# A change to a kernel

A Trainium2 kernel in raw Bass. Each change is traced through the code before it is run; then its result is given, and at the end why.

## The inputs

The reference program's inputs, by name, type and shape:

~~~text
L0_attn_x: float32 [8, 512, 128]
L0_attn_q_w: float32 [128, 128]
L0_attn_q_b: float32 [128]
L0_attn_k_w: float32 [128, 128]
L0_attn_k_b: float32 [128]
L0_attn_v_w: float32 [128, 128]
L0_attn_v_b: float32 [128]
L0_attn_conv_w: float32 [128, 1, 3]
L0_attn_conv_b: float32 [128]
L0_attn_out_w: float32 [128, 128]
L0_attn_out_b: float32 [128]
L0_ffn_Wg: float32 [128, 8]
L0_ffn_W1: float32 [8, 128, 512]
L0_ffn_b1: float32 [8, 512]
L0_ffn_W2: float32 [8, 512, 128]
L0_ffn_b2: float32 [8, 128]
L1_attn_qkv_w: float32 [384, 128]
L1_attn_qkv_b: float32 [384]
L1_attn_out_w: float32 [128, 128]
L1_attn_out_b: float32 [128]
L1_ffn_ln1_w: float32 [128]
L1_ffn_ln1_b: float32 [128]
L1_ffn_q_w: float32 [128, 128]
L1_ffn_q_b: float32 [128]
L1_ffn_k_w: float32 [128, 128]
L1_ffn_k_b: float32 [128]
L1_ffn_v_w: float32 [128, 128]
L1_ffn_v_b: float32 [128]
L1_ffn_o_w: float32 [128, 128]
L1_ffn_o_b: float32 [128]
L1_ffn_ln2_w: float32 [128]
L1_ffn_ln2_b: float32 [128]
L1_ffn_router_w: float32 [128, 16]
L1_ffn_fc1_w: float32 [16, 128, 512]
L1_ffn_fc1_b: float32 [16, 512]
L1_ffn_fc2_w: float32 [16, 512, 128]
L1_ffn_fc2_b: float32 [16, 128]
~~~

## The kernel

This version passes the check below. Parts that the changes do not touch are left out, as marked.

~~~python
from contextlib import ExitStack
import concourse.bass as bass
from concourse import mybir
P = 128
F32 = mybir.dt.float32
BF16 = mybir.dt.bfloat16
I32 = mybir.dt.int32
ALU = mybir.AluOpType
ACT = mybir.ActivationFunctionType
AX = mybir.AxisListType
B, S, C = 8, 512, 128
T = B * S
NT = T // P
TB = S // P
H, D = 16, 8
G = 4
HG = H // G
SCORE_SCALE = float(D) ** -0.5
EPS = 1e-5
# ... lines 20 to 34 stand in the diff
O_BANK = 6
MISC = 7
GT_BANKS, GL_BANK = (0, 6), 1
ROOT_SEED = 0x5F1FFFF9
# ... lines 39 to 41 left out
RING_E = 4
class Signal:
    def __init__(self, handle):
        self.h, self.base = handle, 0
    def at(self, n):
        return self.h, n + self.base
def broadcast_rows(ap, n):
    return ap.unsqueeze(1).to_broadcast([P, n, ap.shape[1]])
# ... lines 50 to 53 left out
class Chain:
    def __init__(self, eng, step):
        self.eng, self.step, self.n = eng, step, 0
    def link(self, ins):
        ins.then_inc(self.step.h, 1)
        self.n += 1
        self.eng.wait_ge(*self.step.at(self.n))
# ... lines 61 to 123 left out
def front_rows(eng, k, src, i):
    rows = k.xn[:, i * S:(i + 1) * S]
    normalise(eng, k, src, i, k.rstd, lambda t: rows[:, t * P:(t + 1) * P]).then_inc(k.sig.gx_ready.h, 1)
# ... lines 127 to 145 left out
def front_scores(nc, act, k, E, i, bank):
    s = k.sig
    act.wait_ge(*s.gl_full.at(i + 1))
    nc.scalar.activation(k.logits[:, i * (TB * E):(i + 1) * (TB * E)], k.PS[:, bank, 0:TB * E],
                         ACT.Copy).then_inc(s.gl_free.h, 1)
def store_rows(sp, k, i):
    s = k.sig
# ... lines 153 to 155 left out
def combine(nc, k, dve, dst, i, c):
    s = k.sig
    if c == 0:
        dve.wait_ge(*s.gathered[i].at(16 * 2))
    else:
        dve.wait_ge(*s.combined.at(2 * i + 1))
    for t in range(i * TB, (i + 1) * TB):
# ... lines 163 to 171 stand in the diff
                     k.y_rows[c * T + i * S:c * T + (i + 1) * S, :]
                     .rearrange("(t p) c -> p t c", p=P)).then_inc(k.sig.gathered[i].h, 16)
def front_counts(k):
    s = k.sig
    return {s.gx_ready: B, s.gT_full: B, s.gT_free: B, s.gl_full: B, s.gl_free: B}
def attention(nc, k, segments, front, E):
    s, PS = k.sig, k.PS
    seg = lambda b: segments[b // B]
    weights = lambda b: seg(b).w
    here = lambda tile, b: tile[:, (b % B) * S:(b % B + 1) * S]
    causal, conv = segments[0].causal, segments[0].w.conv_w is not None
    nk = S // 2 if conv else S
    KB = nk // P
# ... lines 185 to 192 stand in the diff
                  + [(kb, heads, S - kb * P) for kb in (2, 3) for heads in ((0, 2), (1, 3))])
        maxes = ([(3, (h,), 512) for h in (1, 0, 3, 2)] + [(2, (h,), 384) for h in (1, 0, 3, 2)]
                 + [(qb, heads, (qb + 1) * P) for qb in (1, 0) for heads in ((1, 3), (0, 2))])
        when = {"value_p": 2, "max_T": 2, "o_out": 2, "nm": 2, "o_T": 5, "value0": 8, "x_T": 5, "k": 8, "ctx_T": 8,
                "q": 11, "v": 11, "out": 11, "value1": 11, "moments": 4, "f_moments": 4, "f_T": 8, "f_l": 11,
                "late0": 0, "late2": 6, "late_root": 0}
        early, late = ((0,), (1,)), (2, 3)
    else:
        chunks = [(kb, (h,), 512) for kb in range(KB) for h in (0, 1, 2, 3)]
        maxes = [(qb, heads, nk) for qb in range(TB) for heads in ((1, 3), (0, 2))]
        when = {"value_p": 2, "max_T": 2, "o_out": 2, "nm": 2, "o_T": 4, "x_T": 5, "k": 5, "ctx_T": 5, "value0": 6,
                "q": 7, "v": 7, "out": 7, "moments": 3, "f_moments": 3, "f_T": 5, "f_l": 7,
                "late0": 0, "late2": 4, "late_root": 0}
        early, late = ((0,),), (1,)
    NCH, NMX = len(chunks), len(maxes)
    at = [sum(len(c[1]) * c[2] for c in chunks[:i]) for i in range(NCH)]
# ... lines 209 to 213 left out
    def order(u):
        b, g = u // G, u % G
        events = [("value_p", u - 1)] if u else []
        if u and u % 2 == 0:
            events += [("o_out", u // 2 - 1), ("o_T", u // 2 - 1)]
        if u + 1 < U:
            events += [("max_T", u + 1), ("nm", u + 1)]
        if g == 0 and b + 1 < NB:
# ... lines 222 to 231 stand in the diff
            events += [("f_moments", b - 1)]
        f = b - 3 - FIRST
        if f >= 0 and (g == 1 or b == NB - 1 and g > 1):
            events += [("f_T", b - 4 + g)]
        if f >= 0 and g == (1 if b == NB - 1 else 3):
            events += [("f_l", b - 3)]
        if b == NB - 1 and g > 1:
            events += [("f_l", b - 4 + g)]
        if g == 0 and b:
            events += [("ctx_T", b - 1)]
        if g == 1 and b:
            events += [("out", b - 1)]
        if g == 1 and b + 2 < NB:
            events += [("x_T", b + 2)]
        if g == 2 and b + 2 < NB:
            events += [("q", b + 2)]
# ... lines 248 to 257 left out
    ENTRY = ("x_T", "q", "k")
    with nc.Block() as block:
        @block.tensor
        def _(pe):
# ... lines 262 to 272 left out
            def max_tile(u, t):
                b, g = u // G, u % G
                qb, heads, n = maxes[t]
                half, bank = heads[0] % 2, MX_BANK + t % RING
                if t == 0:
                    pe.wait_ge(*s.qk_landed[g].at(64 * (b + 1)))
                if before(u, t, NMX) > 0:
                    pe.wait_ge(*s.max_taken.at(before(u, t, NMX)))
                rows = slice(half * HALF, half * HALF + KMAX)
                for i, h in enumerate(heads):
                    mm = pe.matmul(PS[:, bank, i * n:(i + 1) * n], k.qa[rows, b % 2, g, h // 2, qb * P:(qb + 1) * P],
                                   k.ka[rows, b % 2, g, h // 2, 0:n], start=True, stop=not causal)
                    if causal:
                        mm = mask(bank, (i + 1) * n - P, half, k.mask_q)
                mm.then_inc(s.max_full.h, 1)
            def max_transpose(u):
                pe.wait_ge(*s.max_taken.at((u + 1) * NMX))
                take_misc()
                pe.transpose(PS[0:16, MISC, 0:P], k.mx[:, u % 2, :], k.ident[:, :]).then_inc(s.mT_full.h, 1)
                misc[0] = (s.mT_free, u + 1)
            def project(name, b):
                if name == "x_T":
                    pe.wait_ge(*s.xa_ready.at(b + 1))
                    take_misc()
                    for t in range(TB):
                        mm = pe.transpose(PS[:, MISC, t * P:(t + 1) * P], k.xa[:, t, :], k.ident[:, :])
                    mm.then_inc(s.xT_full.h, 1)
                    misc[0] = (s.xT_free, b + 1)
                if name == "q":
                    pe.wait_ge(*s.xT_free.at(b + 1))
                    take_misc()
                    pe.matmul(PS[:, MISC, :], weights(b).wq, k.xnT[:, 1:S + 1], start=True, stop=True).then_inc(s.q_full.h, 1)
                    misc[0] = (s.q_free, b + 1)
                kv = k.xdT if conv else k.xnT[:, 1:S + 1]
                if name == "k":
                    if conv:
                        pe.wait_ge(*s.xd_ready.at(b + 1))
                    take_misc()
                    pe.matmul(PS[:, MISC, 0:nk], weights(b).wk, kv[:, 0:nk], start=True, stop=True).then_inc(s.k_full.h, 1)
                    misc[0] = (s.k_free, b + 1)
                if name == "v":
                    take_misc()
                    for t in range(KB):
                        mm = pe.matmul(PS[:, MISC, t * P:(t + 1) * P], kv[:, t * P:(t + 1) * P], weights(b).wv,
                                       start=True, stop=True)
                    mm.then_inc(s.v_full.h, 1)
                    misc[0] = (s.v_free, b + 1)
# ... lines 320 to 336 left out
            def tail(name, n):
# ... lines 338 to 365 left out
                if name == "f_l":
# ... lines 367 to 369 left out
                    front_logits(pe, k, front, E, MISC)
                    misc[0] = (s.gl_free, i + 1)
            def score_chunk(u, c):
                b, g = u // G, u % G
                kb, heads, n = chunks[c]
                half, bank = heads[0] % 2, SC_BANK + c % RING
# ... lines 376 to 380 left out
                rows = slice(half * HALF, half * HALF + KSC)
                for i, h in enumerate(heads):
                    mm = pe.matmul(PS[:, bank, i * n:(i + 1) * n], k.ka[rows, b % 2, g, h // 2, kb * P:(kb + 1) * P],
                                   k.qa[rows, b % 2, g, h // 2, q0:S], start=True, stop=not causal)
# ... lines 385 to 401 stand in the diff
                        score_chunk(u, n)
                    elif name == "max":
                        max_tile(u + 2, n)
                    elif name == "max_T":
                        max_transpose(n)
                    elif name == "value_p":
                        for kb in late:
                            values(n, kb)
                    elif name[:-1] == "value":
                        for kb in early[int(name[-1])]:
                            values(n, kb)
                    elif name in ("x_T", "q", "k", "v"):
                        project(name, n)
                    elif name in ("o_T", "ctx_T", "out", "f_T", "f_l"):
# ... lines 416 to 422 left out
        def _(act):
            def chunk(u, c):
                kb, heads, n = chunks[c]
# ... lines 426 to 431 left out
            def copy(name, n):
                if name == "x_T":
                    act.wait_ge(*s.xT_full.at(n + 1))
                    if n >= 1:
                        act.wait_ge(*s.v_full.at(n - 1) if n >= 2 else s.v_full.at(1))
                        act.wait_ge(*s.k_full.at(n))
                        if conv:
                            act.wait_ge(*s.xd_ready.at(n))
                    if weights(n).ln_w is not None:
                        nc.scalar.activation(k.xnT[:, 1:S + 1], PS[:, MISC, :], ACT.Identity, scale=weights(n).ln_w,
                                             bias=weights(n).ln_b).then_inc(s.xT_free.h, 1)
                    else:
                        nc.scalar.activation(k.xnT[:, 1:S + 1], PS[:, MISC, :], ACT.Copy).then_inc(s.xT_free.h, 1)
                if name == "q":
                    act.wait_ge(*s.q_full.at(n + 1))
                    if n >= 1:
                        act.wait_ge(*s.qp_ready.at(n))
                    nc.scalar.activation(k.q32, PS[:, MISC, :], ACT.Identity, bias=weights(n).qb).then_inc(s.q_free.h, 1)
                if name == "k":
                    act.wait_ge(*s.k_full.at(n + 1))
                    if n >= 1:
                        act.wait_ge(*s.kp_ready.at(n))
                    nc.scalar.activation(k.k32[:, 0:nk], PS[:, MISC, 0:nk], ACT.Identity, bias=weights(n).kb).then_inc(s.k_free.h, 1)
                if name == "nm":
                    act.wait_ge(*s.mT_full.at(n + 1))
                    if n >= 2:
                        act.wait_ge(*s.nm_ready.at(n - 1))
                    nc.scalar.activation(k.nm32[:, n % 2, 0, :], PS[0:16, MISC, 0:P], ACT.Copy,
                                         scale=-1.0).then_inc(s.mT_free.h, 1)
                if name == "o_out":
                    act.wait_ge(*s.pv_done.at(2 * n + 2))
                    if n >= 1:
                        act.wait_ge(*s.oT_full.at(n))
                    nc.scalar.activation(k.osb, PS[:, O_BANK, :], ACT.Copy).then_inc(s.o_free.h, 1)
                if name == "ctx_T":
                    act.wait_ge(*s.cT_full.at(n + 1))
                    if n >= 1:
                        act.wait_ge(*s.out_full.at(n))
                    nc.scalar.activation(k.ctxT, PS[:, MISC, :], ACT.Identity, bias=weights(n).vb).then_inc(s.cT_free.h, 1)
                if name == "f_T":
# ... lines 472 to 481 stand in the diff
                        chunk(u, n)
                    elif name in ("x_T", "q", "k", "nm", "o_out", "ctx_T", "f_T", "f_l"):
                        copy(name, n)
            copy("o_out", U // 2 - 1)
            for name in ("ctx_T", "f_T", "f_l"):
                copy(name, NB - 1)
        @block.vector
        def _(dve):
            chain = Chain(dve, s.ln_step)
            def entry(step, b):
                if step < 2:
                    combine(nc, k, dve, seg(b).src, b, step)
                else:
                    if b in LATE_ENTRY.values():
                        dve.wait_ge(*s.late_combined.at(b - min(LATE_ENTRY.values()) + 1))
                    else:
                        dve.wait_ge(*s.combined.at(2 * b + 2))
                    chain.link(moments(nc, k, chain, seg(b).src, b))
            def entry_deviations(group):
                first, n = ENTRY_GROUPS[group]
                deviations(nc, k, chain, columns(first, n), seg(0).twice).then_inc(s.st_ready.h, 1)
            def enter(group):
                first, n = ENTRY_GROUPS[group]
                for b in range(first, first + n):
                    for step in range(3):
                        entry(step, b)
                entry_deviations(group)
            def later_moments(b):
                dve.wait_ge(*s.res_done.at(b - B + 1))
                moments(nc, k, chain, seg(b).src, b % B).then_inc(s.mo_ready.h, 1)
                dve.wait_ge(*s.mo_ready.at(b - B + 1))
# ... lines 513 to 515 left out
            def norm(b):
                dve.wait_ge(*s.st_ready.at(entered(b)))
                if b >= 1:
                    dve.wait_ge(*s.xT_full.at(b))
                src, dst, twice = seg(b).src, seg(b).dst, seg(b).twice
                normalise(nc.vector, k, src, b, k.rstd2 if twice else k.rstd,
                          lambda t: k.xa[:, t, :]).then_inc(s.xa_ready.h, 1)
                if twice:
                    normalise(nc.vector, k, src, b, k.rstd,
                              lambda t: here(dst, b)[:, t * P:(t + 1) * P]).then_inc(s.base_ready.h, 1)
            def convolve(b):
                dve.wait_ge(*s.xT_free.at(b + 1))
                if b >= 1:
                    dve.wait_ge(*s.v_full.at(b))
                    dve.wait_ge(*s.k_full.at(b))
                    dve.wait_ge(*s.xd_ready.at(b))
                tap = lambda j: k.xnT[:, j:j + S].rearrange("p (t two) -> p t two", two=2)[:, :, 0]
                w = weights(b)
                nc.vector.tensor_scalar(k.cv[:, 0, :], tap(1), w.conv_w[:, 1:2], w.conv_b,
                                        ALU.mult, ALU.add).then_inc(s.cv_step.h, 1)
                dve.wait_ge(*s.cv_step.at(2 * b + 1))
                nc.vector.scalar_tensor_tensor(k.cv[:, 1, :], tap(0), w.conv_w[:, 0:1], k.cv[:, 0, :],
                                               ALU.mult, ALU.add).then_inc(s.cv_step.h, 1)
                dve.wait_ge(*s.cv_step.at(2 * b + 2))
                nc.vector.scalar_tensor_tensor(k.xdT, tap(2), w.conv_w[:, 2:3], k.cv[:, 1, :],
                                               ALU.mult, ALU.add).then_inc(s.xd_ready.h, 1)
# ... lines 542 to 547 left out
            def max_tile(u, t):
                qb, heads, n = maxes[t]
                dve.wait_ge(*s.max_full.at(u * NMX + t + 1))
                if t == 0 and u >= 2:
                    dve.wait_ge(*s.mT_full.at(u - 1))
                out = k.mx[:, u % 2, :].rearrange("p (f s q) -> p f s q", f=2, q=TB)[:, heads[0] % 2,
                                                                                  heads[0] // 2:heads[-1] // 2 + 1, qb]
                nc.vector.tensor_reduce(out, PS[:, MX_BANK + t % RING, 0:len(heads) * n]
                                        .rearrange("p (h n) -> p h n", n=n), AX.X, ALU.max).then_inc(s.max_taken.h, 1)
            def tail(name, n):
                if name == "o_T":
# ... lines 559 to 561 left out
                    nc.vector.reciprocal(k.rec[:, :, :], o_T[:, :, 2 * D:2 * D + 2]).then_inc(s.rec_done.h, 1)
# ... lines 563 to 565 left out
                    nc.vector.tensor_tensor(k.ctx[:, :, pair * 64:pair * 64 + 64].rearrange("p q (h n d) -> p q h n d", h=HG, n=2),
                                            o_T[:, :, 0:2 * D].rearrange("p (q h) (n d) -> p q h n d", h=HG, d=D),
                                            k.rec[:, :, :].rearrange("p (q h) n -> p q h n", h=HG).unsqueeze(4)
                                            .to_broadcast([P, TB, HG, 2, D]), ALU.mult).then_inc(s.oT_free.h, 1)
# ... lines 570 to 575 left out
            def split_first_keys():
                full, n = k.k32[:, 0:nk], nk
                dve.wait_ge(*s.k_free.at(1))
                hi, mid, lo = (k.parts[:, 1, j, 0:n] for j in range(3))
                nc.vector.tensor_copy(hi, full).then_inc(s.sk_step.h, 1)
                dve.wait_ge(*s.sk_step.at(1))
                nc.vector.tensor_tensor(k.restk[:, 0:n], full, hi, ALU.subtract).then_inc(s.sk_step.h, 1)
                dve.wait_ge(*s.sk_step.at(2))
                nc.vector.tensor_copy(mid, k.restk[:, 0:n]).then_inc(s.sk_step.h, 1)
                dve.wait_ge(*s.sk_step.at(3))
                nc.vector.tensor_tensor(lo, k.restk[:, 0:n], mid, ALU.subtract).then_inc(s.kp_ready.h, 1)
            enter(0)
            norm(0)
# ... lines 589 to 603 stand in the diff
                        convolve(n)
                    elif name == "v":
                        value_rows(n)
                    elif name == "max":
                        max_tile(u + 2, n)
                    elif name in ("o_T", "out"):
                        tail(name, n)
                    elif name == "late2":
                        entry(2, n)
                    elif name == "late_root":
                        entry_deviations(n)
                    elif name == "moments":
                        later_moments(n)
                    elif name == "f_moments":
# ... lines 618 to 622 left out
            dve.wait_ge(*s.gx_ready.at(B - 1))
# ... lines 624 to 626 left out
        def _(pool):
            def split(side, b):
                full, n = (k.q32, S) if side == 0 else (k.k32[:, 0:nk], nk)
                pool.wait_ge(*(s.q_free if side == 0 else s.k_free).at(b + 1))
                if b >= 1:
                    pool.wait_ge(*(s.q_written if side == 0 else s.k_written).at(16 * WRITES * b))
                n_before = 2 * b + side - (b >= 1)
                hi, mid, lo = (k.parts[:, side, j, 0:n] for j in range(3))
                pool.tensor_copy(hi, full).then_inc(s.sp_hi.h, 1)
                pool.wait_ge(*s.sp_hi.at(n_before + 1))
                pool.tensor_tensor(k.rest[:, 0:n], full, hi, ALU.subtract).then_inc(s.sp_rest.h, 1)
                pool.wait_ge(*s.sp_rest.at(n_before + 1))
                pool.tensor_copy(mid, k.rest[:, 0:n]).then_inc(s.sp_mid.h, 1)
                pool.wait_ge(*s.sp_mid.at(n_before + 1))
                done = s.qp_ready if side == 0 else s.kp_ready
                pool.tensor_tensor(lo, k.rest[:, 0:n], mid, ALU.subtract).then_inc(done.h, 1)
                pool.wait_ge(*done.at(b + 1))
            def spread(b, g):
# ... lines 645 to 649 left out
                pool.tensor_copy(k.vs[:, g, 0:KB, :, n * D:(n + 1) * D], k.vst[:, 0:KB, pair * 64:pair * 64 + 64]
                                 .rearrange("p t (h n d) -> p t h n d", h=HG, n=2)[:, :, :, n, :]).then_inc(s.vs_ready.h, 1)
            def max_split(u):
                b, g = u // G, u % G
                pool.wait_ge(*s.mT_free.at(u + 1))
                if u >= 2:
                    pool.wait_ge(*s.m_landed[(u - 2) % G].at(48 * ((u - 2) // G + 1)))
                full, rest = k.nm32[:, u % 2, 0, :], k.nm32[:, u % 2, 1, :]
                hi, mid, lo = (k.nm[:, u % 2, j, :] for j in range(3))
                pool.tensor_copy(hi, full).then_inc(s.nm_hi.h, 1)
                pool.wait_ge(*s.nm_hi.at(u + 1))
                pool.tensor_tensor(rest, full, hi, ALU.subtract).then_inc(s.nm_rest.h, 1)
                pool.wait_ge(*s.nm_rest.at(u + 1))
                pool.tensor_copy(mid, rest).then_inc(s.nm_mid.h, 1)
                pool.wait_ge(*s.nm_mid.at(u + 1))
                pool.tensor_tensor(lo, rest, mid, ALU.subtract).then_inc(s.nm_ready.h, 1)
            def norm(b):
                if b < B:
                    pool.wait_ge(*s.st_ready.at(entered(b)))
                pool.wait_ge(*s.xT_full.at(b))
                src, dst, twice, i = seg(b).src, seg(b).dst, seg(b).twice, b % B
                if twice:
                    normalise(pool, k, src, i, k.rstd, lambda t: here(dst, b)[:, t * P:(t + 1) * P])
                normalise(pool, k, src, i, k.rstd2 if twice else k.rstd,
                          lambda t: k.xa[:, t, :]).then_inc(s.xa_ready.h, 1)
            def later_deviations(first, n):
                pool.wait_ge(*s.mo_ready.at(first - B + n))
# ... lines 677 to 686 left out
            def add_results(b):
                four = lambda tile: here(tile, b).rearrange("p (t c) -> p t c", c=C)
                pool.wait_ge(*s.gathered[b].at(16 * 2))
                for c in range(2):
                    rows, gates = four(k.back[c]), k.rv[:, 4 + c, columns(b)].unsqueeze(2).to_broadcast([P, TB, C])
                    steps.link(pool.tensor_tensor(rows, rows, gates, ALU.mult))
                    last = pool.tensor_tensor(four(seg(b).src), four(seg(b).src), rows, ALU.add)
                    if c == 0:
                        steps.link(last)
                last.then_inc(s.late_combined.h, 1)
            steps = Chain(pool, s.pl_step)
            split(0, 0)
# ... lines 699 to 712 stand in the diff
                    spread(b + 1, g - 1)
                f = b - 1 - FIRST
                if g == 2 and f >= 0:
                    if f == B - 2:
                        front_deviations(b - 1, 1)
                    elif f % 2:
                        front_deviations(b - 2, 2)
                    if f != B - 2 and f:
                        next_rows(b - 2)
                if g == 2 and f == B - 2:
                    next_rows(b - 2)
                    next_rows(b - 1)
                if u in LATE_ENTRY:
                    add_results(LATE_ENTRY[u])
                if g == 1 and b + 3 < NB and b % 4 == 1 and b + 3 >= B:
                    later_deviations(b + 3, 4)
                if b + 2 < NB:
                    if g == 0:
                        norm(b + 2)
                    if g == 1:
                        add_bias(b + 2)
                    if g == 3:
                        split(0, b + 2)
                        split(1, b + 2)
            k.pool_steps = steps.n
# ... lines 738 to 760 stand in the diff
                b, g = u // G, u % G
                sp.wait_ge(*s.nm_ready.at(u + 1))
                for j in range(3):
# ... lines 764 to 776 stand in the diff
            load(0, 1)
# ... lines 778 to 783 stand in the diff
                if u + 1 < U:
                    put_max(u + 1)
                if g == 0 and b + 1 < NB:
# ... lines 787 to 794 stand in the diff
                    write_parts(b + 2, 0)
            for i in range(B - 3, B):
                store_rows(sp, k, i)
    counts = {
        s.ln_step: k.entry_steps, s.pl_step: k.pool_steps, s.st_ready: len(ENTRY_GROUPS), s.mo_ready: NB - B, s.fm_ready: B - 1,
        s.steps_landed: 32, s.base_ready: 2 * seg(0).twice, s.combined: 2 * (B - len(LATE_ENTRY)), s.late_combined: len(LATE_ENTRY), s.xn_stored: 16 * B,
        s.xa_ready: NB, s.ob_added: NB, s.xT_full: NB, s.xT_free: NB, s.q_full: NB,
        s.q_free: NB, s.k_full: NB, s.k_free: NB, s.v_full: NB, s.v_free: NB, s.cT_full: NB, s.cT_free: NB,
        s.out_full: NB, s.res_done: NB, s.max_full: U * NMX, s.max_taken: U * NMX,
        s.mT_full: U, s.mT_free: U, s.nm_hi: U, s.nm_rest: U, s.nm_mid: U, s.nm_ready: U, s.pv_done: U, s.o_free: U // 2,
        s.oT_full: U // 2, s.oT_free: U // 2, s.rec_done: U // 2, s.vs_ready: U, s.sc_full: U * NCH, s.pt_ready: U * NCH,
        s.sp_hi: 2 * NB - 1, s.sp_rest: 2 * NB - 1, s.sp_mid: 2 * NB - 1, s.qp_ready: NB, s.kp_ready: NB, s.sk_step: 3,
        s.q_written: 16 * WRITES * NB, s.k_written: 16 * WRITES * NB,
    }
    if conv:
# ... lines 810 to 815 left out
def moe(nc, k, w, src, dst, E, capacity, gate_scale, renorm, src_scale):
    s, PS = k.sig, k.PS
    ST = capacity // P
# ... lines 819 to 827 left out
    with nc.Block() as block:
        @block.tensor
        def _(pe):
# ... lines 831 to 850 left out
            def rows_T(e):
                par, ring = e % 2, e % RING_E
                pe.wait_ge(*s.xe_landed[ring].at(16 * ST * (e // RING_E + 1)))
# ... lines 854 to 894 left out
        def _(act):
            act.wait_ge(*s.diff_ready.at(1))
            nc.scalar.activation(k.ra[:, 0:NE], k.ra[:, 0:NE], ACT.Exp).then_inc(s.exp_ready.h, 1)
            act.wait_ge(*s.diff_ready.at(2))
            nc.scalar.activation(k.rv[:, 6, :], k.rv[:, 6, :], ACT.Exp).then_inc(s.exp_ready.h, 1)
# ... lines 900 to 907 left out
        def _(dve):
# ... lines 909 to 994 left out
            def rows(e):
# ... lines 996 to 1008 left out
            def result(e):
                ring = e % RING_E
                dve.wait_ge(*s.y_full.at(e + 1))
                if e >= RING_E:
                    dve.wait_ge(*s.y_stored[ring].at(16 * ST * (e // RING_E)))
# ... lines 1014 to 1025 left out
        def _(pool):
            def fetch(e):
                for t in range(ST):
                    n = e * ST + t
                    pool.indirect_dma_start(k.xe[e % RING_E][:, t, :], None, k.xn_dram[:, :],
                                            bass.IndirectOffsetOnAxis(k.idx[:, 0, n:n + 1], 0),
                                            bounds_check=T - 1, oob_is_err=False).then_inc(s.xe_landed[e % RING_E].h, 16)
            def deliver(e):
                pool.wait_ge(*s.y_ready.at(e + 1))
                for t in range(ST):
                    n = e * ST + t
                    pool.indirect_dma_start(k.y_rows[:, :], bass.IndirectOffsetOnAxis(k.idx[:, 1, n:n + 1], 0),
                                            k.ys[e % RING_E][:, t, :], None, bounds_check=2 * T - 1,
                                            oob_is_err=False).then_inc(s.y_stored[e % RING_E].h, 16)
# ... lines 1040 to 1043 left out
            for e in range(E):
                if e + AHEAD < E:
# ... lines 1046 to 1050 left out
        def _(sp):
            def load_weights(j, par):
                e = 2 * j + par
                if not (isinstance(j, int) and j < 1):
                    sp.wait_ge(*s.yT_full.at(e - 1))
                sp.dma_start(k.w1[:, par, :], w.w1[bass.ds(e * C, C), :]).then_inc(s.w1_landed[par].h, 16)
                sp.dma_start(k.w2[:, par, :, :], w.w2[bass.ds(e * FH, FH), :].rearrange("(f p) c -> p f c", p=P))\
# ... lines 1058 to 1063 stand in the diff
        s.h_full: FC * E, s.act_done: FC * E, s.yT_full: E, s.yT_free: E, s.y_full: E, s.y_ready: E,
    }
    for group in (s.w1_landed, s.w2_landed):
        counts |= {x: 16 * PAIRS for x in group}
    for group in (s.xe_landed, s.y_stored):
        counts |= {x: 16 * ST * (E // RING_E) for x in group}
    for signal, n in counts.items():
        signal.base += n
class Signals:
    def __init__(self, new):
# ... lines 1074 to 1078 left out
        self.x_landed = [new(f"x_landed{i}") for i in range(B)]
# ... lines 1080 to 1090 left out
        self.sp_hi, self.sp_rest, self.sp_mid = new("sp_hi"), new("sp_rest"), new("sp_mid")
        self.sk_step = new("sk_step")
# ... lines 1093 to 1124 left out
        self.y_stored = [new(f"y_stored{i}") for i in range(RING_E)]
# ... lines 1126 to 1132 left out
def program(nc, a, out):
    ctx = ExitStack()
    with ctx:
        def sb(name, shape, dt=F32):
            return ctx.enter_context(nc.sbuf_tensor(name, [P] + shape, dt))
        k = Buffers()
        k.sig = Signals(lambda name: Signal(ctx.enter_context(nc.semaphore(name))))
# ... lines 1140 to 1143 left out
        s_ident = ctx.enter_context(nc.semaphore("ident_made"))
        s_vs = ctx.enter_context(nc.semaphore("vs_zeroed"))
        s_down = ctx.enter_context(nc.semaphore("down_made"))
        s_fill = ctx.enter_context(nc.semaphore("const_filled"))
        s_mask = ctx.enter_context(nc.semaphore("masks_made"))
        s_ones, s_steps = ctx.enter_context(nc.semaphore("ones_set")), ctx.enter_context(nc.semaphore("steps_made"))
# ... lines 1150 to 1154 left out
        k.ident, k.identh = sb("ident", [P]), sb("identh", [2, P], BF16)
        k.mask_q, k.mask_k = sb("mask_q", [2, P], BF16), sb("mask_k", [2, P], BF16)
        k.q_steps, k.k_steps = sb("q_steps", [2, S], BF16)[0:TB], sb("k_steps", [S], BF16)[0:TB]
        k.tri, k.onesb, k.ones_t = sb("tri", [P], BF16), sb("onesb", [P], BF16), sb("ones_t", [NT])
        down_i = sb("down_i", [16], I32)
        down8, down16 = sb("down8", [8]), sb("down16", [16])
        k.xa, k.st, k.mv = sb("xa", [TB, C]), sb("st", [TB * 6]), sb("mv", [NT, 2])
        k.dev, k.tmp, k.rstd, k.rstd2 = sb("dev", [4 * TB]), sb("tmp", [4 * TB]), sb("rstd", [NT]), sb("rstd2", [NT])
        k.pdev, k.ptmp = sb("pdev", [4 * TB]), sb("ptmp", [4 * TB])
        k.xnT = sb("xnT", [S + 2])
        k.xdT = sb("xdT", [S // 2])[:, :]
        k.cv = sb("cv", [2, S // 2])
        k.q32, k.k32 = sb("q32", [S])[:, :], sb("k32", [S])
        k.rest, k.restk = sb("rest", [S]), sb("restk", [S])
        k.parts = sb("parts", [2, 3, S], BF16)
        k.vst = sb("vst", [TB, C])
        k.vs = sb("vs", [G, TB, HG, 32])
        k.qa, k.ka = sb("qa", [2, G, 2, S], BF16), sb("ka", [2, G, 2, S], BF16)
        k.mx = sb("mx", [2, 16])
# ... lines 1174 to 1179 stand in the diff
        k.pt = sb("pt", [2, 5120])
        k.at_rank = k.pt[:, :, :].bitcast(BF16)[:, :, 0:NT * P]
        k.back = (k.xn, hid)
        k.rows_back = lambda c, t: k.back[c][:, t * C:(t + 1) * C]
        k.logits, k.ra, k.rb, k.rc, k.rd = (sb(f"r{i}", [NT * 16]) for i in range(5))
        k.onehot = sb("onehot", [2, NT * 16], BF16)
        k.rv, k.before, k.idx = sb("rv", [10, NT]), sb("before", [16]), sb("idx", [2, 64], I32)
        k.xfT = k.rd
        k.count, k.lane, k.row_high = sb("count", [P]), sb("lane", [1]), sb("row_high", [2, NT], BF16)
        count_i, lane_i, high_i = sb("count_i", [P], I32), sb("lane_i", [1], I32), sb("high_i", [2 * NT], I32)
        k.in_tile = k.xn[:, :].bitcast(BF16).rearrange("p (c n) -> p c n", c=2)
        part = lambda i, n=1: k.pt[:, :, i * S:(i + n) * S]
        k.hT = part(0, FC).rearrange("p e (f n) -> p e f n", f=FC)
        k.w2 = part(4).rearrange("p e (f c) -> p e f c", f=FC)
        rows = lambda i: [part(i)[:, e, :].rearrange("p (t c) -> p t c", c=C) for e in range(2)]
# ... lines 1195 to 1202 stand in the diff
        loads = []
        def weight(name, src, n=C):
            tile = sb(name, [n])
            loads.append((tile[:, :], src))
# ... lines 1207 to 1244 left out
        with nc.Block() as block:
            @block.sync
            def _(sp):
                for i in range(B):
                    sp.dma_start(x[:, i * S:(i + 1) * S].rearrange("p (t c) -> p t c", c=C),
                                 a["x"][i].rearrange("(t p) c -> p t c", p=P)).then_inc(k.sig.x_landed[i].h, 16)
                sp.wait_ge(s_zero, 1)
                for half in range(2):
                    n = ROWS_Y // 2
                    sp.dma_start(k.y_rows[half * n:(half + 1) * n, :].rearrange("(p r) c -> p (r c)", p=P),
# ... lines 1255 to 1261 stand in the diff
                    sp.dma_start(k.ka[row:row + TB, :, :, :, :].rearrange("r b g s t -> r (b g s) t"),
                                 k.k_steps[:, :].unsqueeze(1).to_broadcast([TB, 4 * G, S])).then_inc(s_rows, 16)
                sp.wait_ge(k.zeroed, 32)
                sp.wait_ge(s_rows, 32)
            @block.tensor
            def _(pe):
                pe.wait_ge(s_ident, 1)
                pe.wait_ge(s_gate, 16)
                for i in range(B):
                    pe.wait_ge(*k.sig.gx_ready.at(i + 1))
                    if i >= 2:
                        pe.wait_ge(*k.sig.gT_free.at(i - 1))
                    front_transposes(pe, k, i, GT_BANKS[i % 2])
                    pe.wait_ge(*k.sig.gT_free.at(i + 1))
                    if i >= 1:
                        pe.wait_ge(*k.sig.gl_free.at(i))
                    front_logits(pe, k, ffn0, 8, GL_BANK)
            @block.scalar
            def _(act):
# ... lines 1281 to 1286 left out
                for i in range(B):
# ... lines 1288 to 1291 left out
            def _(dve):
                chain = Chain(dve, k.sig.ln_step)
                nc.vector.memset(hid[:, :], 0.0).then_inc(s_zero, 1)
                for i in range(B):
                    dve.wait_ge(*k.sig.x_landed[i].at(16))
                    chain.link(moments(nc, k, chain, x, i))
# ... lines 1298 to 1305 stand in the diff
                dve.wait_ge(s_vs, 1)
                for n in range(2):
                    nc.vector.memset(k.vs[:, n::2, :, :, 2 * D + n:2 * D + n + 1], 1.0)
                dve.wait_ge(s_down, 2)
                nc.vector.tensor_copy(k.count[:, :], count_i[:, :])
# ... lines 1311 to 1315 left out
            def _(pool):
                pool.memset(k.ident[:, :], 0.0).then_inc(s_fill, 1)
                pool.wait_ge(s_fill, 1)
                pool.affine_select(out=k.ident[:, :], in_=k.ident[:, :], compare_op=ALU.not_equal, fill=1.0, base=0,
                                   pattern=[[-1, P]], channel_multiplier=1).then_inc(s_ident, 1)
                pool.iota(down_i[:, :], pattern=[[-1, 16]], base=16, channel_multiplier=0).then_inc(s_down, 1)
                pool.iota(count_i[:, :], pattern=[[1, P]], base=0, channel_multiplier=0)
                pool.iota(lane_i[:, :], pattern=[[0, 1]], base=0, channel_multiplier=1)
                pool.iota(high_i[:, :], pattern=[[P, 2 * NT]], base=-2 * T, channel_multiplier=0).then_inc(s_down, 1)
# ... lines 1325 to 1331 left out
                pool.memset(k.tri[:, :], 1.0).then_inc(s_fill, 1)
                pool.wait_ge(s_fill, 2)
                for half in range(2):
                    if half:
                        pool.wait_ge(s_mask, 1)
                    for j in range(2):
                        at = lambda m: m[half * HALF:(half + 1) * HALF, j, :]
                        row = HALF * j
                        pool.affine_select(out=at(k.identh), in_=at(k.identh), compare_op=ALU.not_equal, fill=1.0,
                                           base=row, pattern=[[-1, P]], channel_multiplier=1)
                        pool.affine_select(out=at(k.mask_q), in_=at(k.mask_q), compare_op=ALU.is_ge, fill=MASKED,
                                           base=row, pattern=[[-1, P]], channel_multiplier=1)
                        ins = pool.affine_select(out=at(k.mask_k), in_=at(k.mask_k), compare_op=ALU.is_ge, fill=MASKED,
                                                 base=-row, pattern=[[1, P]], channel_multiplier=-1)
                    ins.then_inc(s_mask, 1)
                pool.wait_ge(s_mask, 2)
                for table, first in ((k.q_steps[:, 1, :], 0), (k.k_steps[:, :], HALF)):
                    pool.affine_select(out=table, in_=table, compare_op=ALU.is_ge, fill=0.0, base=-first,
                                       pattern=[[1, S]], channel_multiplier=-P).then_inc(s_steps, 1)
                pool.wait_ge(s_steps, 2)
                for table, first in ((k.q_steps[:, 1, :], 0), (k.k_steps[:, :], HALF)):
                    ins = pool.affine_select(out=table, in_=table, compare_op=ALU.is_ge, fill=0.0, base=first + HALF - 1,
# ... lines 1354 to 1360 stand in the diff
        def experts0():
            moe(nc, k, ffn0, x, x, 8, 256, 0.5, ("add", 1e-9), 0.0)
        def experts1():
# ... lines 1364 to 1373 left out
        with nc.Block() as block:
            @block.vector
            def _(dve):
                for i in range(B):
                    for c in range(2):
# ... lines 1379 to 1386 stand in the diff
                    sp.dma_start(out[i].rearrange("(t p) c -> p t c", p=P),
                                 x[:, i * S:(i + 1) * S].rearrange("p (t c) -> p t c", c=C)).then_inc(s_out, 16)
                sp.wait_ge(s_out, 16 * B)
# ... lines 1390 to 1420 left out
~~~

## The check

Each version is built for the chip and then run in the instruction-level simulator with its race detector on. The run must end, and the outputs must be finite and agree with the reference within bounds. A version can fail by a data race, a semaphore race, a deadlock, NaN or inf, wrong values, a read of memory that it has not written, or a refusal by the build. The simulator fills memory that was never written with NaN and refuses most reads of bytes that still belong to an earlier tile.

## Change 1, to the kernel above

~~~diff
--- before.py
+++ after.py
@@ -20,15 +20,15 @@
 MASKED = -1e30
 FH = 512
 FC = FH // P
-Q_PARTS = (0, 0, 1, 0, 2, 1)
-K_PARTS = (0, 1, 0, 2, 0, 1)
-NPROD = len(Q_PARTS)
+NPROD = 6
+Q_ROWS = (slice(0, 6, 2), slice(1, 6, 4), slice(3, 4))
+K_ROWS = (slice(3, 6), slice(1, 3), slice(0, 1))
 ROWS = NPROD * D
 HALF = P // 2
 KMAX = ROWS + TB
 MROW = KMAX
 KSC = MROW + 3
-WRITES = NPROD
+WRITES = 3
 SC_BANK = 0
 MX_BANK = 3
 RING = 3
@@ -163,9 +163,6 @@
         ins = nc.vector.scalar_tensor_tensor(dst[:, t * P:(t + 1) * P], k.rows_back(c, t), k.rv[:, 4 + c, t:t + 1],
                                              dst[:, t * P:(t + 1) * P], ALU.mult, ALU.add)
     ins.then_inc(s.combined.h, 1)
-def results_stored(sp, k):
-    for ring in range(RING_E):
-        sp.wait_ge(*k.sig.y_stored[ring].at(0))
 def load_results(sp, k, i):
     for c in range(2):
         sp.dma_start(k.back[c][:, i * S:(i + 1) * S].rearrange("p (t c) -> p t c", c=C),
@@ -185,8 +182,9 @@
     NB = B * len(segments)
     U = 4 * NB
     FIRST = NB - B
-    ENTRY_GROUPS = ((0, 1), (1, 1), (2, 2), (4, 4))
-    LATE_ENTRY = {1: 4, 2: 5, 5: 6, 6: 7}
+    ENTRY_GROUPS = ((0, 1), (1, 1), (2, 1), (3, 1), (4, 2), (6, 2))
+    LATE_ENTRY = {-1: 2, 1: 3, 2: 4, 5: 5, 6: 6, 9: 7}
+    LATE_ROOT = {3: 3, 7: 4, 11: 5}
     entered = lambda b: sum(first <= b for first, n in ENTRY_GROUPS)
     if causal:
         chunks = ([(0, (h,), 512) for h in (0, 1, 2, 3)] + [(1, (h,), 384) for h in (0, 1, 2, 3)]
@@ -222,10 +220,10 @@
             events += [("v", b + 1)]
         if u in LATE_ENTRY:
             events += [("late0", LATE_ENTRY[u])]
-        if u - 1 in LATE_ENTRY:
+        if u - 1 in LATE_ENTRY and u:
             events += [("late2", LATE_ENTRY[u - 1])]
-        if u == max(LATE_ENTRY) + 2:
-            events += [("late_root", 3)]
+        if u in LATE_ROOT:
+            events += [("late_root", LATE_ROOT[u])]
         if g == 3 and B <= b + 7 < NB:
             events += [("moments", b + 7)]
         if g == 2 and b - 1 >= FIRST:
@@ -385,17 +383,17 @@
                     if causal:
                         mm = mask(bank, i * n, half, k.mask_k)
                 mm.then_inc(s.sc_full.h, 1)
-            for b in range(2):
-                for name in ENTRY:
-                    project(name, b)
-                if b == 0:
-                    project("v", b)
+            for name in ENTRY + ("v",):
+                project(name, 0)
             pe.wait_ge(*s.steps_landed.at(32))
-            for u in range(2):
-                for t in range(NMX):
-                    max_tile(u, t)
-                if u == 0:
-                    max_transpose(u)
+            for t in range(NMX):
+                max_tile(0, t)
+            max_transpose(0)
+            for t in range(NMX):
+                max_tile(1, t)
+                if t in (2, 5):
+                    project(ENTRY[t // 3], 1)
+            project("k", 1)
             for u in range(U):
                 for name, n in order(u):
                     if name == "score":
@@ -472,10 +470,12 @@
                     front_columns(nc, act, k, front, n - FIRST, MISC)
                 if name == "f_l":
                     front_scores(nc, act, k, E, n - FIRST, MISC)
-            for b in range(2):
-                for name in ENTRY:
-                    copy(name, b)
+            nc.scalar.activation(k.spare[:, 0:1], k.ident[:, 0:1], ACT.Exp)
+            for name in ENTRY:
+                copy(name, 0)
             copy("nm", 0)
+            for name in ENTRY:
+                copy(name, 1)
             for u in range(U):
                 for name, n in order(u):
                     if name == "score":
@@ -589,15 +589,17 @@
             enter(1)
             if conv:
                 convolve(0)
-            norm(1)
             split_first_keys()
             value_rows(0)
-            if conv:
-                convolve(1)
-            enter(2)
-            for u in range(2):
-                for t in range(NMX):
-                    max_tile(u, t)
+            norm(1)
+            for t in range(NMX):
+                max_tile(0, t)
+            for t in range(NMX):
+                max_tile(1, t)
+                if t == 5 and conv:
+                    convolve(1)
+            entry(2, 2)
+            entry_deviations(2)
             for u in range(U):
                 for name, n in order(u):
                     if name == "x_T" and conv:
@@ -699,14 +701,16 @@
             for g in range(G):
                 spread(0, g)
             add_bias(0)
+            add_results(LATE_ENTRY[-1])
+            max_split(0)
             add_bias(1)
             split(0, 1)
-            max_split(0)
-            split(1, 1)
             for u in range(U):
                 b, g = u // G, u % G
                 if u + 1 < U:
                     max_split(u + 1)
+                if u == 0:
+                    split(1, 1)
                 if g == 0 and b >= 1:
                     spread(b, 3)
                 if g >= 1 and b + 1 < NB:
@@ -738,23 +742,30 @@
         @block.sync
         def _(sp):
             def write_parts(b, side):
-                parts, n, scratch = ((Q_PARTS, S, k.q_dram), (K_PARTS, nk, k.k_dram))[side]
+                where, n, scratch = ((Q_ROWS, S, k.q_dram), (K_ROWS, nk, k.k_dram))[side]
                 ready, written = ((s.qp_ready, s.q_written), (s.kp_ready, s.k_written))[side]
                 if b >= 2:
                     for g in range(G):
                         sp.wait_ge(*s.qk_landed[g].at(64 * (b - 1)))
-                sp.wait_ge(*ready.at(b + 1))
-                for r, part in enumerate(parts):
-                    sp.dma_start(scratch[b % 2, r, :, :, 0:n].rearrange("d h t -> h d t"),
-                                 k.parts[:, side, part, 0:n]).then_inc(written.h, 16)
+                n_before = 2 * b + side - (b >= 1)
+                for part, rows in enumerate(where):
+                    if part == 2:
+                        sp.wait_ge(*ready.at(b + 1))
+                    elif b == 0 and side == 1:
+                        sp.wait_ge(*s.sk_step.at((1, 3)[part]))
+                    else:
+                        sp.wait_ge(*(s.sp_hi, s.sp_mid)[part].at(n_before + 1))
+                    count = len(range(rows.start, rows.stop, rows.step or 1))
+                    sp.dma_start(scratch[b % 2, :, :, rows, 0:n].rearrange("h d r t -> (h d) r t"),
+                                 k.parts[:, side, part, 0:n].unsqueeze(1).to_broadcast([P, count, n])).then_inc(written.h, 16)
             def load(b, g):
                 if b >= 2:
                     sp.wait_ge(*s.sc_full.at((4 * (b - 2) + g + 1) * NCH))
                 for arr, scratch, written, n in ((k.qa, k.q_dram, s.q_written, S), (k.ka, k.k_dram, s.k_written, nk)):
                     sp.wait_ge(*written.at(16 * WRITES * (b + 1)))
                     for half in range(2):
-                        heads = scratch[b % 2, :, :, g // 2 * 2 * HG:(g // 2 + 1) * 2 * HG, 0:n]\
-                            .rearrange("r d (s f n) t -> (r d) f s n t", f=2, n=2)
+                        heads = scratch[b % 2, g // 2 * 2 * HG:(g // 2 + 1) * 2 * HG, :, :, 0:n]\
+                            .rearrange("(s f n) d r t -> (d r) f s n t", f=2, n=2)
                         sp.dma_start(arr[half * HALF:half * HALF + ROWS, b % 2, g, :, 0:n],
                                      heads[:, half, :, g % 2, :]).then_inc(s.qk_landed[g].h, 16)
             def put_max(u):
@@ -764,13 +775,12 @@
                     row = MROW + j
                     sp.dma_start(k.qa[row:row + HALF + 1:HALF, b % 2, g, :, :].rearrange("f s (q t) -> f (s q) t", t=P),
                                  k.nm[:, u % 2, j, :]).then_inc(s.m_landed[g].h, 16)
+            for i in range(1, B - 4):
+                load_results(sp, k, i)
             for half in range(2):
                 row = half * HALF + ROWS
                 sp.dma_start(k.qa[row:row + TB, :, :, :, :].rearrange("r b g s t -> r (b g s) t"),
                              k.q_steps[:, causal, :].unsqueeze(1).to_broadcast([TB, 4 * G, S])).then_inc(s.steps_landed.h, 16)
-            results_stored(sp, k)
-            for i in range(B - 2):
-                load_results(sp, k, i)
             for side in range(2):
                 write_parts(0, side)
             load(0, 0)
@@ -778,6 +788,7 @@
             put_max(0)
             load(0, 2)
             load(0, 3)
+            load_results(sp, k, B - 4)
             write_parts(1, 0)
             for u in range(U):
                 b, g = u // G, u % G
@@ -787,8 +798,8 @@
                     write_parts(b + 1, 1)
                 if b + 1 < NB:
                     load(b + 1, g)
-                if u in (1, 2):
-                    load_results(sp, k, B - 3 + u)
+                if u in (2, 3, 4):
+                    load_results(sp, k, B - 5 + u)
                 if g == 2 and b - 3 >= FIRST:
                     store_rows(sp, k, b - 3 - FIRST)
                 if g == 3 and b + 2 < NB:
@@ -1058,6 +1069,9 @@
                     .then_inc(s.w2_landed[par].h, 16)
             for e in range(E):
                 load_weights(e // 2, e % 2)
+            for ring in range(RING_E):
+                sp.wait_ge(*s.y_stored[ring].at(16 * ST * (E // RING_E)))
+            load_results(sp, k, 0)
     counts = {
         s.choice_ready: 2, s.diff_ready: 2, s.exp_ready: 2, s.rank_full: 2,
         s.rt_step: k.route_steps, s.idx_ready: 1, s.marks_ready: 2, s.inv_full: 1, s.eT_full: E, s.eT_free: E,
@@ -1174,6 +1188,7 @@
         k.nm32 = sb("nm32", [2, 2, P])[0:16]
         k.nm = sb("nm", [2, 3, P], BF16)[0:16]
         k.osb = sb("osb", [S])[:, :]
+        k.spare = sb("spare", [1])
         k.rec = sb("rec", [TB * HG, 2])
         k.ctx = sb("ctx", [TB, C])
         k.ctxT = sb("ctxT", [S])[:, :]
@@ -1195,8 +1210,8 @@
         k.xe, k.ys = rows(5) + rows(9), rows(6) + [k.vst, k.ctx]
         k.yT = k.qa[:, :, 0:2, :, :].rearrange("p b g s t -> p b (g s t)").bitcast(F32)
         k.xeT, k.w1 = part(7), part(8)
-        k.q_dram = nc.dram_tensor("q_parts", (2, NPROD, D, H, S), BF16).ap()
-        k.k_dram = nc.dram_tensor("k_parts", (2, NPROD, D, H, S), BF16).ap()
+        k.q_dram = nc.dram_tensor("q_parts", (2, H, D, NPROD, S), BF16).ap()
+        k.k_dram = nc.dram_tensor("k_parts", (2, H, D, NPROD, S), BF16).ap()
         ROWS_Y = 2 * T
         k.xn_dram = nc.dram_tensor("xn_rows", (T, C), F32).ap()
         k.y_rows = nc.dram_tensor("y_rows", (ROWS_Y, C), F32).ap()
@@ -1255,7 +1270,7 @@
                                  hid[:, :]).then_inc(k.zeroed, 16)
                 for i in range(B):
                     store_rows(sp, k, i)
-                sp.wait_ge(s_ones, 1)
+                sp.wait_ge(s_ones, 2)
                 sp.wait_ge(s_steps, 3)
                 for half in range(2):
                     row = half * HALF + ROWS
@@ -1298,8 +1313,6 @@
                     chain.link(deviations(nc, k, chain, columns(i), False))
                     front_rows(nc.vector, k, x, i)
                 k.first_steps = chain.n
-                nc.vector.memset(k.ka[32:64, :, :, :, :], 1.0)
-                nc.vector.memset(k.ka[96:128, :, :, :, :], 1.0).then_inc(s_ones, 1)
                 nc.vector.memset(k.onesb[:, :], 1.0)
                 nc.vector.memset(k.ones_t[:, :], 1.0)
                 nc.vector.memset(k.xnT[:, 0:1], 0.0)
@@ -1354,7 +1367,11 @@
                                              pattern=[[-1, S]], channel_multiplier=P)
                 ins.then_inc(s_steps, 1)
                 pool.affine_select(out=k.tri[:, :], in_=k.tri[:, :], compare_op=ALU.is_gt, fill=0.0, base=0,
-                                   pattern=[[1, P]], channel_multiplier=-1)
+                                   pattern=[[1, P]], channel_multiplier=-1).then_inc(s_fill, 1)
+                pool.wait_ge(s_fill, 3)
+                pool.memset(k.ka[32:64, :, :, :, :], 1.0).then_inc(s_ones, 1)
+                pool.wait_ge(s_ones, 1)
+                pool.memset(k.ka[96:128, :, :, :, :], 1.0).then_inc(s_ones, 1)
         first = {k.sig.ln_step: k.first_steps, k.sig.xn_stored: 16 * B} | front_counts(k)
         for signal, n in first.items():
             signal.base += n
@@ -1379,8 +1396,7 @@
                         combine(nc, k, dve, x, i, c)
             @block.sync
             def _(sp):
-                results_stored(sp, k)
-                for i in range(B):
+                for i in range(1, B):
                     load_results(sp, k, i)
                 for i in range(B):
                     sp.wait_ge(*k.sig.combined.at(2 * i + 2))
~~~

### Trace

1. Hunks in order.
- Part tables become `Q_ROWS`/`K_ROWS`; `WRITES` goes 6 to 3.
- `results_stored` is dropped.
- `ENTRY_GROUPS`, `LATE_ENTRY` and the new `LATE_ROOT` change; `order` follows them.
- The PE, ACT, DVE and Pool preludes are reordered; ACT gains an Exp into `k.spare`.
- `write_parts` and `load` use a new DRAM layout, and `write_parts` waits on `sp_hi`, `sp_mid` and `sk_step`.
- `load_results` calls move; number 0 goes to the end of `moe`.
- The `k.ka` memsets go from DVE to Pool; `s_ones` now reaches 2.
- The final block loads 1..7.

2. Are all six products kept? Q: part 0 in rows 0,2,4, part 1 in rows 1,5, part 2 in row 3. K: part 0 in rows 3,4,5, part 1 in rows 1,2, part 2 in row 0. The pairs by row are (0,2), (1,1), (0,1), (2,0), (0,0), (1,0). The old pairs were (0,0), (0,1), (1,0), (0,2), (2,0), (1,1), which is the same set. Row order inside the contraction is free provided both operands share it.

3. Is the layout consistent? The write target `"h d r t -> (h d) r t"` has strides h = 48·S and d = 6·S, so it merges, and partition p = 8h+d as before. The counts from `len(range(...))` are 3, 2 and 1. The source repeats by broadcast, and the destination names each element once, which the Trainium skill's DMA page asks for. The read `(d r)` has strides 6S and S and merges into 48 rows = `ROWS`. Both qa and ka use it. For conv only `0:256` of K is written and only `0:256` is read.

4. Can a DMA read a part before it is written? Pool's splits run (0,0), (0,1), (1,1), (0,2), (1,2), with `n_before` 0, 1, 2, 3, 4. SP's formula `2 * b + side - (b >= 1)` gives the same numbers. Part 0 waits `sp_hi`, part 1 `sp_mid`, part 2 `ready`. For (1,0), DVE makes hi at `sk_step` 1 and mid at 3, matching `(1, 3)[part]`. Later Pool and DVE only read hi and mid. The next overwrite waits `q_written` or `k_written` at 48·b, and three writes of 16 give exactly 48. The counts use `WRITES` too.

5. Can different increments meet `kp_ready.at(1)`? DVE makes the first, Pool the second in `split(1,1)`. That split waits `k_free.at(2)`, and ACT's `copy("k", 1)` waits `kp_ready.at(1)` first. The order is fixed.

6. PE prelude: x_T0, q0, k0, v0, all max tiles of u=0, transpose 0, then u=1 tiles with x_T1 after t=2, q1 after t=5, and k1 last. ACT has x_T0, q0, k0, nm0, x_T1, q1, k1, the same MISC order. DVE: `norm(1)` gives `xa_ready` 2 before any max tile; it waits `xT_full.at(1)`, which is early on PE. `convolve(1)` comes after max tile (1,5) and waits `xT_free.at(2)`, whose transpose PE issued after t=2. PE's tiles 6 and on may wait for ring slots, but DVE's convolution needs none of them. k1 then has `xd_ready` 2. Overwriting `xnT` for x_T1 waits `v_full.at(1)`, `k_full.at(1)` and `xd_ready.at(1)`; q0 was consumed earlier by ACT's own wait. The banks are 3 to 5 for max and 7 for MISC, so they do not meet.

7. Does the Pool prelude close a cycle? It adds result 2 (waiting `gathered[2]`, loaded among SP's first three DMAs), then `max_split(0)` waits `mT_free.at(1)`, which ACT's nm0 gives. nm0 depends on qk loads of b=0, whose parts come from `split(0, 0)` and DVE's key split, both earlier. Then `split(0,1)` waits `q_free.at(2)`, reachable after nm0. SP at `put_max(0)` waits `nm_ready` 1, available by then; its `load(0,1)` precedes, so PE's u=1 tiles proceed. At u=0, Pool does `max_split(1)` and then `split(1,1)`; SP does `put_max(1)` and then `write_parts(1, 1)`, in the same order. PE's transpose 1 needs only `max_taken` 2·NMX. No cycle appears.

8. Late entries. Pool adds 2 (prelude), 3 (u=1), 4 (u=2), 5 (u=5), 6 (u=6), 7 (u=9). `late_combined` is b-2+1 = 1..6, in that order. DVE entry 2 is explicit, and `and u` removes its duplicate at u=0. Entries 3, 4, 5, 6, 7 run at u=2, 3, 6, 7, 10. Roots: group 3 at u=3, group 4 (b=4,5) at u=7, group 5 (b=6,7) at u=11, each after its entries. Pool's `norm(2)` at u=0 needs `st_ready` 3, `norm(3)` at u=4 needs 4, `norm(4)` at u=8 needs 5, and `norm(6)` at u=16 needs 6. Each comes from the DVE prelude or an earlier DVE unit. `combined` totals 2·(8-6) = 4, for entries 0 and 1 only.

9. Are all results loaded once? In attention: 1,2,3, then 4, then u=2,3,4 give 5,6,7. Number 0 comes from `moe`. Pool uses 5 at u=5 and 7 at u=9, after their loads. The final block takes 1..7 plus 0 from the last `moe`. `gathered` increments go through the handle, so emitting number 0 before any base change alters nothing: the consumer's `at(32)` still names the total.

10. Is `load_results(sp, k, 0)` in `moe` safe? It reads `y_rows` after SP waits every ring at `16 * ST * (E // RING_E)`, the same total as `counts`; full counts mean landed data. SP's later loads inherit that order, which replaces `results_stored`. It writes `k.xn` columns 0..511 and `hid`. `k.xn` aliases `k.in_tile`; by name this belongs to the routing that makes `k.idx`, ahead of every fetch and delivery, though its uses are in left-out lines. Whether `moe` touches `hid` is also in left-out lines; the printed ones show none.

11. The `ka` memsets: Pool increments `s_fill` to 3 on `tri`, waits 3, fills 32:64 (`s_ones` 1), waits, then fills 96:128 (`s_ones` 2). SP waits 2 before writing rows 48..51 and 112..115, so those writes cannot be overwritten. Pool waits for nothing new from SP. Any other `s_ones` user would be in an unseen line. bf16 in SBUF is legal for Pool.

12. `k.spare` takes 4 bytes of data. The Exp reads `k.ident`, made in the first block, and nothing reads the result. It is legal SBUF to SBUF on ACT.

13. Weighing: layout, counts and prelude order all closed. The riskiest new access is the `moe` tail load into `k.xn`/`hid`, closed on printed lines by the wait on all four `y_stored` rings. Next comes the early read of hi, closed by `sp_hi.at(n_before + 1)`. The forecast is a pass, with residual doubt over the left-out `moe` lines.

Verdict before the run: it passes the check (chance of passing: 84 in 100).

### Result

The version passed the check. It also gave the right result on a Trainium2 chip.

## Why change 1 passed

A near version failed with a data race:

~~~text
RaceCondition: Serialization hazard (Pool instruction with Q7 core 2 writing SBUF partitions 32-47 then Pool instruction with Q7 core 0 writing SBUF partitions 32-47): the earlier instruction is Pool instruction #36 and engine Pool is only synchronized with Pool instructions through #33 when the current instruction issues; two Q7 cores both reading, or both writing, the same 16 SBUF partitions at the same time can corrupt data and hang the Pool engine (seen on trn2 hardware). Make the Pool engine wait for the earlier instruction's completion before it issues the current one.
Earlier instruction:
[cut]
~~~

From that version to this one:

~~~diff
--- before.py
+++ after.py
@@ -1271,5 +1271,5 @@
                 for i in range(B):
                     store_rows(sp, k, i)
-                sp.wait_ge(s_ones, 1)
+                sp.wait_ge(s_ones, 2)
                 sp.wait_ge(s_steps, 3)
                 for half in range(2):
@@ -1368,6 +1368,8 @@
                 ins.then_inc(s_steps, 1)
                 pool.affine_select(out=k.tri[:, :], in_=k.tri[:, :], compare_op=ALU.is_gt, fill=0.0, base=0,
-                                   pattern=[[1, P]], channel_multiplier=-1)
-                pool.memset(k.ka[32:64, :, :, :, :], 1.0)
+                                   pattern=[[1, P]], channel_multiplier=-1).then_inc(s_fill, 1)
+                pool.wait_ge(s_fill, 3)
+                pool.memset(k.ka[32:64, :, :, :, :], 1.0).then_inc(s_ones, 1)
+                pool.wait_ge(s_ones, 1)
                 pool.memset(k.ka[96:128, :, :, :, :], 1.0).then_inc(s_ones, 1)
         first = {k.sig.ln_step: k.first_steps, k.sig.xn_stored: 16 * B} | front_counts(k)
~~~

The easiest place to break is the move of the two `k.ka` memsets from DVE to Pool. `k.tri` is a full-height `affine_select`: started at partition 0, its Q7 core 2 writes partitions 32-47. The memset of `k.ka[32:64, ...]` starts at 32, and cores are counted from the operand's start, so its core 0 writes 32-47. The GPSIMD page states that consecutive Pool instructions are no barrier between cores. The message adds that two cores writing the same 16 partitions can corrupt data and hang the engine.

`pool.wait_ge(s_fill, 3)` closes this. Two memsets raise `s_fill` to 2, and the `tri` select's new increment makes 3. In the near version the select had no increment and the first memset no wait. The message pairs core 2 with core 0 on 32-47, instruction #36 with Pool synchronized only through #33; #36 is likely the `tri` select.

The two memsets cover disjoint partitions, 32-63 and 96-127. `pool.wait_ge(s_ones, 1)` orders the first before the second, and SP's `sp.wait_ge(s_ones, 2)` then covers both before SP writes rows 48 to 51 and 112 to 115. Removing only those `s_ones` changes was not run. The old kernel filled `k.ka` on DVE, so this Pool pair did not exist.

The trace in hindsight. The forecast was right, but the deciding risk was only half seen. Step 11 recounts `s_fill` to 3 and `s_ones` to 2 correctly, yet uses them for SP's row writes and never asks which Q7 cores share partitions 32-47.

Step 7 is false twice. "loaded among SP's first three DMAs": `range(1, B - 4)` gives 1, 2, 3 at two DMAs each, six in all, and result 2 is the third and fourth. "PE's transpose 1 needs only `max_taken` 2·NMX": `max_transpose` also calls `take_misc()`, with `misc[0]` left at `k_free` 2; its body is left out, and no cycle follows.

Step 13 ranks the `moe` tail load riskiest. Steps 9 to 11 rest partly on left-out lines; the pass settles their doubts for the checker, and the chip run gave right values.

To carry over. When fills move to Pool with a nonzero start partition, count the Q7 cores from each operand's start and find a completion wait between neighbouring Pool instructions in which different cores touch the same 16 partitions.
